# A change to a kernel

A Trainium2 kernel in raw Bass. Each change is traced through the code before it is run; then its result is given, and at the end why.

## The inputs

The reference program's inputs, by name, type and shape:

~~~text
x: float32 [4, 64, 256, 256]
L0_conv_kw1: float32 [1, 1, 8, 8, 2]
L0_conv_kw2: float32 [1, 1, 8, 8, 2]
L0_conv_qw1: float32 [1, 1, 8, 8, 2]
L0_conv_qw2: float32 [1, 1, 8, 8, 2]
L0_conv_vw1: float32 [1, 1, 8, 8, 2]
L0_conv_vw2: float32 [1, 1, 8, 8, 2]
L0_conv_mix_w1: float32 [1, 1, 32, 32, 2]
L0_conv_mix_w2: float32 [1, 1, 32, 32, 2]
L0_conv_mix_bias: float32 [1]
L0_conv_mix_skip_w: float32 [1, 1]
L0_conv_mix_skip_b: float32 [1]
L0_conv_mix_norm_w: float32 [1]
L0_conv_mix_norm_b: float32 [1]
L0_conv_norm1_w: float32 [1]
L0_conv_norm1_b: float32 [1]
L0_conv_an_w: float32 [1]
L0_conv_an_b: float32 [1]
L0_conv_norm2_w: float32 [1]
L0_conv_norm2_b: float32 [1]
L0_conv_mon_w: float32 [1]
L0_conv_mon_b: float32 [1]
~~~

## The kernel

This version passes the check below. Parts that the changes do not touch are left out, as marked.

~~~python
import numpy as np
from contextlib import ExitStack
import concourse.bass as bass
from concourse import mybir
B, IMGS, H, W = 4, 64, 256, 256
GROUPS, GW = 32, 8
HC = WC = 2
NU, NV = 64, 32
LU, LV = 17, 8
LOW = LU * LV
U0 = 8
PAIRS, QUADS, NG = IMGS // 2, IMGS // 4, IMGS // 8
TABLES = 17
LAG = 3
RING = 4
QRING = 8
AHEAD = 8
HALVED = (0, PAIRS - 2, PAIRS - 1)
SPLIT = 5
WARM = (2, 4)
PIECES = ((0, 2), (2, 2 * SPLIT), (2 * SPLIT, QUADS))
EPS = 1e-5
LOGIT_SCALE = float(64 * 64) * 64.0
SCALARS = 9
SC_N1W, SC_N1B, SC_AW, SC_N2W, SC_K, SC_MW, SC_OW, SC_AB, SC_OB = range(SCALARS)
U_ORDER = np.concatenate([np.arange(-8, 9), np.arange(9, 32), np.arange(-32, -8)])
def place(image):
    return 4 * (image // 4) + 2 * (image % 2) + image // 2 % 2
def tables():
# ... lines 30 to 44 left out
    inv_h = np.tile(np.stack([np.cos(ang(u, h)), -np.sin(ang(u, h))], 1), (2, 1, 1))
    v, w = np.arange(NV), np.arange(W)
    both = np.where(v == 0, 1, 2)[:, None]
    inv_w = np.tile(np.concatenate([both * np.cos(ang(v, w)), -both * np.sin(ang(v, w))]), (2, 1))
# ... lines 49 to 54 left out
    row, col = p[:, None], np.arange(32)[None, :]
# ... lines 56 to 65 left out
def spectral_block(nc, x, mix_re, mix_im, mix_mirror, low_w, low_mix, scalars,
                   t_fwd, t_w, t_inv_h, t_inv_w, t_group, t_eye, t_side, t_pair, t_mirror, t_turn, t_rows, t_sel, out):
    F32 = mybir.dt.float32
    ALU = mybir.AluOpType
    ACT = mybir.ActivationFunctionType
    AX = mybir.AxisListType
    MUL, ADD, SUB = ALU.mult, ALU.add, ALU.subtract
    ctx = ExitStack()
    with ctx:
        def sb(name, shape, dt=F32):
            return ctx.enter_context(nc.sbuf_tensor(name, shape, dt))
        def sem(name):
            return ctx.enter_context(nc.semaphore(name))
        X = sb("X", [128, IMGS, HC, W])
        Y = sb("Y", [128, WC, 2, IMGS, NU])
        SQ = sb("SQ", [128, RING, HC * W])
        T = sb("T", [128, 4, W])
        QP = sb("QP", [128, QRING, GROUPS])
        FWD = sb("FWD", [128, HC, 128])
        GWT = sb("GWT", [128, WC, 2, 2, NV])
        GWR = sb("GWR", [128, WC, 2, 2, NV])
        TURN = sb("TURN", [128, 128])
        INVH = sb("INVH", [128, 2, H])
        INVW = sb("INVW", [128, W])
        GROUP = sb("GROUP", [128, 16])
        EYE = sb("EYE", [IMGS, IMGS])
        SIDE = sb("SIDE", [IMGS, 128])
        PAIR = sb("PAIR", [IMGS, PAIRS])
        ROWS = sb("ROWS", [128, 10])
        MIRROR = sb("MIRROR", [128, 32])
        SEL = sb("SEL", [128, GROUPS])
        ONES = sb("ONES", [128, 128])
        SC = sb("SC", [128, SCALARS])
        KK = sb("KK", [128, 6])
        LW = sb("LW", [IMGS, 3, 2, LOW])
        LM = sb("LM", [IMGS, 2, LOW])
        OLOW = sb("OLOW", [IMGS, LOW])
        MIX = sb("MIX", [128, 2, NV])
        OMEGA = sb("OMEGA", [128, NV])
        FP = sb("FP", [128, 32])
        SCL = sb("SCL", [128, PAIRS])
        BIA = sb("BIA", [128, PAIRS])
        C2 = sb("C2", [128, IMGS])
        ALPHA = sb("ALPHA", [128, 2, 8, GROUPS])
        STA = sb("STA", [IMGS, 64])
        MR = sb("MR", [128, 6, GROUPS])
        MW = sb("MW", [128, 3, WC])
        SUMS = sb("SUMS", [128, 3])
        IM = sb("IM", [IMGS, 36])
        Xf = X[:, :, :, :].rearrange("p i a w -> p i (a w)")
        S = Y[:, 0, 0, :, :].rearrange("p (q t j) n -> p q t j n", t=2, j=2)
        sqf = SQ[0:IMGS, :, :].rearrange("p a n -> p (a n)")
        low3 = lambda ap, r: ap.rearrange("p (r n) -> p r n", r=r)
        QKV = sqf[:, 0:6 * LOW].rearrange("p (n r k) -> p n r k", n=3, r=2)
        TMP = sqf[:, 6 * LOW:10 * LOW].rearrange("p (n r k) -> p n r k", n=2, r=2)
        ZT, ZT0 = SQ[:, 0, :], SQ[0:64, 1, 0:IMGS]
        XL = low3(sqf[:, 10 * LOW:12 * LOW], 2)
        AT = low3(sqf[:, 12 * LOW:15 * LOW], 3)
        tf = T[0:IMGS, :, :].rearrange("p a n -> p (a n)")
        PR = tf[:, 0:2 * IMGS].rearrange("p (n i) -> p n i", n=2)
        XL2 = tf[:, 128:128 + 2 * LOW]
        EARLY = tf[:, 400:528]
        XO = low3(tf[:, 400:400 + 2 * LOW], 2)
        OWN, TOT, PAD = (T[:, 2, :][:, 160 + 32 * 0:224], T[:, 3, 0:64], T[:, 3, 64:128])
        late = Y[0:IMGS, 1, 1, :, :].rearrange("p i u -> p (i u)")
        A, MA, D = (low3(late[:, 64 * i:64 * i + 2 * LOW], 2) for i in (16, 24, 32))
        EI = late[:, 64 * 32 + 2 * LOW:64 * 32 + 2 * LOW + IMGS]
        spare = Y[:, 0, 1, 20:24, :].rearrange("p i u -> p (i u)")
        RC, E2 = spare[0:IMGS, 0:96], spare[0:IMGS, 96:160]
        FPH = spare[:, 160:224]
# ... lines 136 to 139 left out
        MRE, MIM, MMIR = af[:, 0:NV], af[:, NV:2 * NV], af[:, 2 * NV:2 * NV + 2]
        QT = Y[:, 1, 1, 0:8, :]
# ... lines 142 to 144 left out
        def bank(name):
            return ctx.enter_context(nc.psum_tensor(name, [128, 512], F32))
# ... lines 147 to 149 left out
        psB = bank("psB")
# ... lines 151 to 153 left out
        psA, psQ = psT[1], psP[0]
# ... lines 155 to 170 left out
        link = sem("link")
# ... lines 172 to 186 left out
        logits_made = sem("logits_made")
        max_made = sem("max_made")
        exp_made = sem("exp_made")
        probs_made = sem("probs_made")
        probs_turned = sem("probs_turned")
        probs_kept = sem("probs_kept")
        att_made = sem("att_made")
        att_squared = sem("att_squared")
        att_kept = sem("att_kept")
        raw_made = sem("raw_made")
# ... lines 197 to 201 left out
        mode_weighted = sem("mode_weighted")
        products = sem("products")
        turned = sem("turned")
        energy_sum = sem("energy_sum")
        var_made = sem("var_made")
        root_made = sem("root_made")
        coef_made = sem("coef_made")
        coef_spread = sem("coef_spread")
        scl_kept = sem("scl_kept")
        c2_kept = sem("c2_kept")
        d_made = sem("d_made")
        d_turned = sem("d_turned")
        d_added = sem("d_added")
        s_ready = sem("s_ready")
        alpha_made = sem("alpha_made")
        one_added = sem("one_added")
        vector_alpha = sem("vector_alpha")
# ... lines 219 to 223 left out
        def by_vector(b, i):
            return b == B - 1 and i % 4 == 3 and i >= 16
        def scaled_by_pool(b, n):
            return 64 * b + n - (max(n // 4 - 4, 0) if b == B - 1 else 0)
        def second(b):
            return LAG if b < B - 1 else 1
        def out_bank(b, n):
            return (psP + [psB])[n % 4]
        def second_bank(b):
            return psY[1] if b < B - 1 else psY[0]
        def coef_bank(b, part):
            return second_bank(b) if part else psT[1]
        def low_bank(b, part):
            return second_bank(b) if part else psB
        def factors(n):
            q = n // 4 - 4
            return psY[1][:, GROUPS * q:GROUPS * q + 1] if q < 6 else psY[0][:, GROUPS * (q - 6):GROUPS * (q - 6) + 1]
        def image(nb, n):
            return AHEADx[n // 4][:, n % 4, :, :] if nb and n < AHEAD else X[:, n, :, :]
        def flat_image(nb, n):
            return AHEADf[n // 4][:, n % 4, :] if nb and n < AHEAD else Xf[:, n, :]
        def image_in(nb, n):
            return (ahead_in[n // 4], 16 * nb) if nb and n < AHEAD else (loaded(n), 16 * nb + 16)
        def loaded(n):
            return load_first[n // 2] if n % 2 == 0 and n // 2 in HALVED else load_done[n // 2]
        def over(ap, dims):
            return bass.AP(ap.tensor, ap.offset, [list(ap.ap[0])] + dims)
        x_v = x.rearrange("b c (p a) w -> b p c (a w)", a=HC)
# ... lines 252 to 254 left out
        def _(sp):
            def load_images(nb, n0, n1, done):
                sp.dma_start(Xf[:, n0:n1, :], x_v[nb, :, n0:n1, :]).then_inc(done, 16)
            def store_images(b, n0, n1, done):
                sp.wait_ge(out_made, 64 * b + n1)
                sp.dma_start(out_v[b, :, n0:n1, :], Xf[:, n0:n1, :]).then_inc(done, 16)
            def load(nb, q):
                if q in HALVED:
                    load_images(nb, 2 * q, 2 * q + 1, load_first[q])
                    load_images(nb, 2 * q + 1, 2 * q + 2, load_done[q])
                else:
                    load_images(nb, 2 * q, 2 * q + 2, load_done[q])
            def reload(nb, q):
                if q in HALVED:
                    sp.wait_ge(store_first[q], 16 * nb)
                    load_images(nb, 2 * q, 2 * q + 1, load_first[q])
                    sp.wait_ge(store_done[q], 16 * nb)
                    load_images(nb, 2 * q + 1, 2 * q + 2, load_done[q])
                else:
                    sp.wait_ge(store_done[q], 16 * nb)
                    load_images(nb, 2 * q, 2 * q + 2, load_done[q])
            def store(b, q):
                if q in HALVED:
                    store_images(b, 2 * q, 2 * q + 1, store_first[q])
                    store_images(b, 2 * q + 1, 2 * q + 2, store_done[q])
                else:
                    store_images(b, 2 * q, 2 * q + 2, store_done[q])
# ... lines 282 to 292 left out
            def batch(b, more):
                if more:
                    sp.wait_ge(products, 8 * b + 5)
                    sp.dma_start(AHEADf[0], x_v[b + 1, :, 0:4, :]).then_inc(ahead_in[0], 16)
                    sp.wait_ge(energy_part, 10 * b + 8)
                    sp.dma_start(AHEADf[1], x_v[b + 1, :, 4:8, :]).then_inc(ahead_in[1], 16)
                for q in range(PAIRS):
                    store(b, q)
                    if more and q > AHEAD // 2:
                        reload(b + 1, q - 1)
                if more:
                    reload(b + 1, PAIRS - 1)
                    for q in range(AHEAD // 2):
                        reload(b + 1, q)
# ... lines 307 to 313 left out
        def _(pe):
            mm = nc.tensor.matmul
            def forward(nb, p):
                if not (isinstance(nb, int) and nb == 0 and p < 2):
                    pe.wait_ge(y_kept, 32 * nb + p - 1)
                for i in range(2):
                    pe.wait_ge(*image_in(nb, 2 * p + i))
                    for c in range(WC):
                        for a in range(HC):
                            last = mm(psY[p % 2][:, (2 * i + c) * 128:(2 * i + c + 1) * 128],
                                      image(nb, 2 * p + i)[:, a, c * 128:(c + 1) * 128], FWD[:, a, :],
                                      start=a == 0, stop=a == HC - 1)
                last.then_inc(y_made, 1)
            def add_squares(nb, k):
                if nb:
                    pe.wait_ge(t_kept, 32 * (nb - 1) + min(2 * (k + LAG + 1) + 2, 32))
                pe.wait_ge(q_summed, 64 * nb + 4 * k + 4)
                quad = QP[:, 4 * (k % 2):4 * (k % 2) + 4, :].rearrange("p i g -> p (i g)")
                mm(psS[:, k:k + 1], quad, ONES[:, 0:1], start=True, stop=True).then_inc(q_added, 1)
            def raw_modes(b, m, steps):
                for step in steps:
                    c, k = step // 2, step % 2
                    for t in range(2):
                        last = mm(psR[m % 2][64 * t:64 * t + 64, :], GWR[:, c, k, :, :].rearrange("p r v -> p (r v)"),
                                  Y[:, c, k, 16 * m + 8 * t:16 * m + 8 * t + 8, :],
                                  start=step == 0, stop=step == 3)
                    if step == 3:
                        last.then_inc(raw_made, 1)
            def turn_modes(b, m):
                if m:
                    pe.wait_ge(mode_weighted, 8 * b + 2 * m - 1)
                pe.wait_ge(raw_kept, 4 * b + m + 1)
                for pair in range(4):
                    for t in range(2):
                        rows = slice(64 * t, 64 * t + 64)
                        last = mm(over(psM[(2 * m + t) % 3][:, 64 * pair:64 * pair + 1], [[256, 2], [1, 64]]),
                                  raw_of(m)[rows, 128 * pair:128 * pair + 128], TURN[rows, :], start=True, stop=True)
                        if pair == 3:
                            last.then_inc(modes_made, 1)
# ... lines 353 to 378 left out
            def energy(b, part):
                pe.wait_ge(energy_part, 10 * b + (6, 10)[part])
                mm(coef_bank(b, part)[0:IMGS, 496:497], FPH, ONES[:, 0:1],
                   start=True, stop=True).then_inc(energy_sum, 1)
            def spread(b, part):
                pe.wait_ge(coef_made, 2 * b + part + 1)
                mm(coef_bank(b, part)[:, 320:416], SIDE[:, :], RC, start=True, stop=True)
                mm(coef_bank(b, part)[:, 416:480], ONES[0:IMGS, :], E2, start=True, stop=True).then_inc(coef_spread, 1)
            def turn_low(b, part):
                j0, j1 = (0, 4 * SPLIT) if part == 0 else (4 * SPLIT, 32)
                pe.wait_ge(d_made, 2 * b + part + 1)
                for r in range(2):
                    for v in range(LV):
                        vals = D[:, r, :].rearrange("p (u v) -> p u v", v=LV)[:, :, v]
                        col = LV * r + v
                        for h in range(2):
                            last = mm(low_bank(b, part)[64 * h:64 * h + LU, col:16 * (j1 - j0):16], vals, EI[:, 2 * j0 + h:2 * j1:2],
                                      start=True, stop=True)
                last.then_inc(d_turned, 1)
            def warm(n):
                for _ in range(n):
                    mm(psZ[0][:, 0:256], ONES[:, :], FWD[:, :, :].rearrange("p a n -> p (a n)"), start=True, stop=True)
            def attend(b):
# ... lines 402 to 425 left out
                mm(psZ[2][0:IMGS, 256:272], ZT0, MIRROR[0:64, 0:16], start=True, stop=True).then_inc(z_made, 1)
                raw_modes(b, 0, (1, 2, 3))
                raw_modes(b, 1, (0,))
                pe.wait_ge(qk_ready, b + 1)
                for n in range(8):
                    o, size = (72, 64) if n // 4 else (0, 72)
                    src = QKV[:, (n % 4) // 2, n % 2, o:o + size]
                    last = nc.tensor.transpose(psQ[0:size, 64 * n:64 * (n + 1)], src, EYE[:, :])
                last.then_inc(qk_turned, 1)
                turn_modes(b, 0)
                pe.wait_ge(qk_kept, 2 * b + 2)
                for n in range(4):
                    size, q, k = ((72, n, 2 + n), (64, 2 + n, 4 + n))[n // 2]
                    last = mm(psB[0:IMGS, 256:320], QT[0:size, q, :], QT[0:size, k, :], start=n == 0, stop=n == 3)
                last.then_inc(logits_made, 1)
                raw_modes(b, 1, (1, 2, 3))
                pe.wait_ge(probs_made, b + 1)
                nc.tensor.transpose(psB[0:IMGS, 320:384], PR[:, 0, :], EYE[:, :]).then_inc(probs_turned, 1)
                turn_modes(b, 1)
                pe.wait_ge(probs_kept, b + 1)
                mm(psA[0:IMGS, 0:2 * LOW], PR[:, 1, :], QKV[:, 2, :, :].rearrange("p r n -> p (r n)"),
                   start=True, stop=True).then_inc(att_made, 1)
                raw_modes(b, 2, (0, 1, 2, 3))
                raw_modes(b, 3, (0,))
                turn_modes(b, 2)
                energy(b, 0)
                raw_modes(b, 3, (1, 2, 3))
                spread(b, 0)
                turn_low(b, 0)
                turn_modes(b, 3)
                inverse_h(b, 0)
            def produce(b, more):
# ... lines 458 to 503 left out
        def _(act):
            def keep_y(nb, p):
                act.wait_ge(y_made, 32 * nb + p + 1)
                i0 = place(2 * p)
                nc.scalar.activation(Y[:, :, :, i0:i0 + 3:2, :].rearrange("p c k i u -> p i (c k) u"),
                                     psY[p % 2][:, :].rearrange("p (i n u) -> p i n u", i=2, u=NU), ACT.Copy)\
                    .then_inc(y_kept, 1)
            def square(nb, n):
                act.wait_ge(*image_in(nb, n))
                if not (isinstance(nb, int) and nb == 0 and n < RING):
                    act.wait_ge(q_summed, 64 * nb + n - RING + 1)
                nc.scalar.activation(SQ[:, n % RING, :], flat_image(nb, n), ACT.Square).then_inc(squared, 1)
            def keep_raw(b, m):
                act.wait_ge(raw_made, 4 * b + m + 1)
                nc.scalar.activation(raw_of(m), psR[m % 2][:, :], ACT.Copy).then_inc(raw_kept, 1)
            def mode_powers(b, g):
                act.wait_ge(modes_made, 8 * b + g + 1)
                nc.scalar.activation(pow_of(g), psM[g % 3][:, 0:256].rearrange("p (j n) -> p j n", j=4),
                                     ACT.Square).then_inc(powers, 1)
            def turn(q0, q1, v1):
                nc.scalar.activation(S[:, q0:q1, 1, :, 0:v1], S[:, q0:q1, 0, :, NV:NV + v1], ACT.Copy)
                return nc.scalar.activation(S[:, q0:q1, 1, :, NV:NV + v1], S[:, q0:q1, 0, :, 0:v1], ACT.Copy, scale=-1.0)
            def turn_group(b, g):
                act.wait_ge(products, 8 * b + g + 1)
                turn(2 * g, 2 * g + 2, NV).then_inc(turned, 1)
            def keep_t(b, p):
                if p in (0, 4 * SPLIT):
                    act.wait_ge(scl_kept, 4 * b + (2 if p == 0 else 4))
                act.wait_ge(t_made, 16 * b + p // 2 + 1)
                if p >= 4:
                    act.wait_ge(synth_made, 64 * b + 2 * p - 6)
                nc.scalar.activation(T[:, p % 4, :], psT[p % 2][:, 0:H], ACT.Identity,
                                     bias=BIA[:, p:p + 1], scale=SCL[:, p:p + 1]).then_inc(t_kept, 1)
            def vector_alphas(b, part):
                if part == 0:
                    act.wait_ge(mode_weighted, 8 * b + 8)
                else:
                    act.wait_ge(d_added, 6 * b + 6)
                    act.wait_ge(powers, 8 * b + 8)
                for i in ((19, 23, 27, 31, 35, 39), (43, 47, 51, 55, 59, 63))[part]:
                    last = nc.scalar.activation(over(factors(i), [[1, GROUPS]]), MR[:, 5, :], ACT.Identity,
                                                bias=ONES[:, 0:1], scale=C2[:, place(i):place(i) + 1])
                last.then_inc(vector_alpha, 1)
            def add_one(b, g):
                act.wait_ge(alpha_made, 8 * b + g + 1)
                al = ALPHA[:, g % 2, :, :].rearrange("p i g -> p (i g)")
                nc.scalar.activation(al, al, ACT.Identity, bias=ONES[:, 0:1], scale=1.0).then_inc(one_added, 1)
            def root(b, part):
                act.wait_ge(var_made, 2 * b + part + 1)
                nc.scalar.activation(IM[:, 29:30], IM[:, 28:29], ACT.Sqrt).then_inc(root_made, 1)
            def low_piece(b, n):
                act.wait_ge(d_added, 6 * b + 2 * n + 2)
                turn(*PIECES[n], LV).then_inc(s_ready, 1)
            def attend(b):
                act.wait_ge(gvar_made, b + 1)
                nc.scalar.activation(MR[:, 4, :], MR[:, 3, :], ACT.Sqrt).then_inc(groot_made, 1)
                act.wait_ge(z_raw, 2 * b + 1)
                nc.scalar.activation(ZT.rearrange("p (n i) -> p n i", n=8),
                                     psZ[0][:, :].rearrange("p (i n) -> p n i", n=8), ACT.Copy).then_inc(z_kept, 1)
                act.wait_ge(z_raw, 2 * b + 2)
                nc.scalar.activation(ZT0, psZ[1][0:64, 0:IMGS], ACT.Copy).then_inc(z_kept, 1)
                act.wait_ge(ivar_made, 3 * b + 1)
                nc.scalar.activation(IM[:, 5:6], IM[:, 4:5], ACT.Sqrt).then_inc(iroot_made, 1)
                keep_raw(b, 0)
                act.wait_ge(qk_turned, b + 1)
                for n in range(2):
                    size = (72, 64)[n]
                    nc.scalar.activation(QT[0:size, 4 * n:4 * n + 4, :].rearrange("p n i -> p (n i)"),
                                         psQ[0:size, 256 * n:256 * (n + 1)], ACT.Copy).then_inc(qk_kept, 1)
                mode_powers(b, 0)
                act.wait_ge(max_made, b + 1)
                nc.scalar.activation(PR[:, 0, :], psB[0:IMGS, 256:320], ACT.Exp, bias=IM[:, 8:9],
                                     scale=LOGIT_SCALE, accum_out=IM[:, 9:10]).then_inc(exp_made, 1)
                mode_powers(b, 1)
                keep_raw(b, 1)
                act.wait_ge(probs_turned, b + 1)
                nc.scalar.activation(PR[:, 1, :], psB[0:IMGS, 320:384], ACT.Copy).then_inc(probs_kept, 1)
                nc.scalar.activation(IM[:, 21:22], IM[:, 20:21], ACT.Sqrt)
                mode_powers(b, 2)
                act.wait_ge(att_made, b + 1)
                nc.scalar.activation(QKV[:, 0, :, :].rearrange("p r n -> p (r n)"), psA[0:IMGS, 0:2 * LOW], ACT.Square,
                                     accum_out=IM[:, 18:19])
                nc.scalar.activation(QKV[:, 1, 0, 0:2 * LU], psA[0:IMGS, 0:2 * LOW:LV], ACT.Square,
                                     accum_out=IM[:, 19:20]).then_inc(att_squared, 1)
                nc.scalar.activation(A.rearrange("p r n -> p (r n)"), psA[0:IMGS, 0:2 * LOW], ACT.Copy).then_inc(att_kept, 1)
                turn_group(b, 0)
                for m in range(2):
                    act.wait_ge(ivar_made, 3 * b + 2 + m)
                    nc.scalar.activation(IM[:, 5 + 17 * m:6 + 17 * m], IM[:, 4:5], ACT.Sqrt).then_inc(iroot_made, 1)
                keep_raw(b, 2)
                turn_group(b, 1)
                for g in range(3, SPLIT):
                    mode_powers(b, g)
                    turn_group(b, g - 1)
                turn_group(b, SPLIT - 1)
                root(b, 0)
                mode_powers(b, SPLIT)
                keep_raw(b, 3)
                add_one(b, 0)
                low_piece(b, 0)
                mode_powers(b, SPLIT + 1)
                keep_t(b, 0)
                keep_t(b, 1)
                low_piece(b, 1)
                turn_group(b, SPLIT)
            def produce(b, more):
                for u in range(QUADS + (LAG if more else 0)):
# ... lines 611 to 614 left out
                    if u == 0:
                        mode_powers(b, SPLIT + 2)
                    if u < 2 * NG - 2 and u % 2 == 0:
                        add_one(b, u // 2 + 1)
# ... lines 619 to 622 left out
                    if u == second(b) + 4:
                        act.wait_ge(d_made, 2 * b + 2)
                    if u == second(b) + 5:
                        low_piece(b, 2)
# ... lines 627 to 641 left out
        def _(pool):
            P = nc.gpsimd
            n_table = [0]
            def setup(ins):
                ins.then_inc(setup_pool, 1)
                n_table[0] += 1
                pool.wait_ge(setup_pool, n_table[0])
            def table(out, a, s1, s2, op0, op1=None):
                return P.tensor_scalar(out, a, s1, s2, op0) if op1 is None else \
                    P.tensor_scalar(out, a, s1, s2, op0, op1)
            def scalar_tables():
                k, mw = SC[:, SC_K:SC_K + 1], SC[:, SC_MW:SC_MW + 1]
                setup(P.tensor_tensor(KK[:, 0:1], mw, SC[:, SC_OW:SC_OW + 1], MUL))
                setup(P.tensor_tensor(KK[:, 0:1], KK[:, 0:1], SC[:, SC_N2W:SC_N2W + 1], MUL))
                setup(P.tensor_tensor(KK[:, 1:2], k, k, MUL))
                setup(P.tensor_tensor(KK[:, 2:3], KK[:, 0:1], k, MUL))
                setup(P.tensor_tensor(KK[:, 3:4], mw, mw, MUL))
                setup(table(KK[:, 3:4], KK[:, 3:4], EPS, None, ADD))
                setup(table(KK[:, 4:5], k, 2.0, None, MUL))
                setup(P.tensor_tensor(KK[:, 5:6], SC[:, SC_AB:SC_AB + 1], SC[:, SC_OB:SC_OB + 1], ADD))
# ... lines 662 to 682 left out
            def low_tables():
# ... lines 684 to 709 left out
                setup(P.memset(LW[:, 2, :, 8 * LV:8 * LV + 1], 0.0))
                P.memset(IM[:, 0:1], 0.0).then_inc(setup_done, 1)
            def weigh(b, g):
                pool.wait_ge(powers, 8 * b + g + 1)
                v = pow_of(g).rearrange("p j (r v) -> p j r v", r=2)
                P.tensor_tensor(v, v, over(OMEGA[:, 0:1], [[0, 4], [0, 2], [1, NV]]), MUL).then_inc(powers_weighted, 1)
            def add_products(b, g):
                pool.wait_ge(mode_weighted, 8 * b + g + 1)
                w = weighted_of(g)
                P.tensor_tensor(S[:, 2 * g:2 * g + 2, 0, :, :].rearrange("p q j n -> p q (j n)"),
                                w[:, 0, :].rearrange("p (q n) -> p q n", q=2),
                                w[:, 1, :].rearrange("p (q n) -> p q n", q=2), ADD).then_inc(products, 1)
            def alphas(b, g):
                if g in (0, SPLIT):
                    pool.wait_ge(c2_kept, 2 * b + 1 + (g > 0))
                P.tensor_tensor(ALPHA[:, g % 2, :, :], over(MR[:, 5, 0:1], [[0, 8], [1, GROUPS]]),
                                over(C2[:, 8 * g:8 * g + 1], [[1, 8], [0, GROUPS]]), MUL).then_inc(alpha_made, 1)
            def scale_x(b, i):
                if b and i < AHEAD:
                    pool.wait_ge(loaded(i), 16 * b + 16)
                v = X[:, i, :, :].rearrange("p a (g j) -> p a g j", j=GW)
                al = over(ALPHA[:, i // 8 % 2, place(i) % 8, 0:1], [[0, HC], [1, GROUPS], [0, GW]])
                P.tensor_tensor(v, v, al, MUL).then_inc(x_scaled, 1)
            def batch(b):
                for g in range(SPLIT + 1):
                    weigh(b, g)
                    if g == SPLIT:
                        alphas(b, 0)
                    add_products(b, g)
                behind = {2: SPLIT + 1, 8 if b < B - 1 else 3: SPLIT + 2}
                for g in range(NG):
                    pool.wait_ge(one_added, 8 * b + g + 1)
                    for i in range(8 * g, 8 * g + 8):
                        if i == 8 * g and g < NG - 1:
                            if b or g:
                                pool.wait_ge(x_scaled, scaled_by_pool(b, 8 * g))
                            alphas(b, g + 1)
                        if i == 4 * LAG + 12 and b < B - 1:
                            pool.wait_ge(coef_made, 2 * b + 2)
                        if i in behind:
                            weigh(b, behind[i])
                            add_products(b, behind[i])
                        if not by_vector(b, i):
                            scale_x(b, i)
            pool.wait_ge(setup_vec, 3)
            pool.wait_ge(tables_in, 16 * TABLES)
            scalar_tables()
            mixer_tables()
# ... lines 758 to 761 left out
        def _(dve):
            V = nc.vector
            class Chain:
                n = 0
            def wait_link():
                dve.wait_ge(link, Chain.n)
            def do(ins):
                ins.then_inc(link, 1)
                Chain.n += 1
            def step(ins):
                do(ins)
                wait_link()
            def tt(out, a, b, op):
                return V.tensor_tensor(out, a, b, op)
            def ts(out, a, s1, s2, op0, op1=None):
                return V.tensor_scalar(out, a, s1, s2, op0) if op1 is None else \
                    V.tensor_scalar(out, a, s1, s2, op0, op1)
            def stt(out, a, s, b, op0, op1):
                return V.scalar_tensor_tensor(out=out, in0=a, scalar=s, in1=b, op0=op0, op1=op1)
            def dot(out, a, b, scale, total):
                return V.tensor_tensor_reduce(out=out, in0=a, in1=b, scale=scale, scalar=0.0, op0=MUL, op1=ADD,
                                              accum_out=total)
            DUMP = TMP[:, 0, :, :]
            im = lambda n: IM[:, n:n + 1]
            kk = lambda n: KK[0:IMGS, n:n + 1]
            sc = lambda n: SC[0:IMGS, n:n + 1]
            n_setup = [0]
            def setup(ins):
                ins.then_inc(setup_vec, 1)
                n_setup[0] += 1
                dve.wait_ge(setup_vec, n_setup[0])
            setup(V.memset(ONES[:, :], 1.0))
            setup(V.memset(IM[:, :], 0.0))
            setup(V.memset(FP[:, :], 0.0))
            def sum_squares(nb, p):
                k = p // 2
                if p % 2 == 0 and not (isinstance(nb, int) and nb == 0 and k < 2):
                    dve.wait_ge(q_added, 16 * nb + k - 1)
                for n in (2 * p, 2 * p + 1):
                    dve.wait_ge(squared, 64 * nb + n + 1)
                    V.tensor_reduce(QP[:, 4 * (k % 2) + place(n) % 4, :],
                                    SQ[:, n % RING, :].rearrange("p (a g j) -> p g a j", a=HC, j=GW),
                                    AX.XY, ADD).then_inc(q_summed, 1)
            def weigh_modes(b, g):
                dve.wait_ge(powers, 8 * b + g + 1)
                tt(weighted_of(g).rearrange("p t (n v) -> p t n v", v=NV),
                   psM[g % 3][:, :].rearrange("p (t n v) -> p t n v", t=2, v=NV),
                   over(MIX[:, 0, 0:1], [[NV, 2], [0, 8], [1, NV]]), MUL).then_inc(mode_weighted, 1)
            def fold_powers(b, g):
                dve.wait_ge(powers_weighted, 8 * b + g + 1)
                V.tensor_reduce(FP[:, 4 * g:4 * g + 4], pow_of(g), AX.X, ADD).then_inc(energy_part, 1)
            def attend(b):
                dve.wait_ge(y_kept, 32 * b + 32)
# ... lines 815 to 820 left out
                tt(PAD.rearrange("p (k i) -> p k i", i=4), over(psS[:, 0:1], [[1, 16], [0, 4]]),
                   over(ROWS[:, 6:7], [[0, 16], [1, 4]]), MUL).then_inc(pad_made, 1)
                dve.wait_ge(totals_made, b + 1)
                n_g = 1.0 / (IMGS * H * GW)
# ... lines 825 to 827 left out
                step(tt(v, q, v, SUB))
                ts(ve, v, 0.0, EPS, ALU.max, ADD).then_inc(gvar_made, 1)
                dve.wait_ge(groot_made, b + 1)
                step(V.reciprocal(r, rt))
# ... lines 832 to 841 left out
                for c in range(WC):
                    ts(Y[:, c, 0, :, U0], Y[:, c, 0, :, U0], MW[:, 2, c:c + 1], None, SUB).then_inc(scaled_w, 1)
                do(V.tensor_copy(STA[:, :], psSta[0:IMGS, 0:64]))
                step(tt(q, r, m, MUL))
                ST, Q = STA[:, 0:32], STA[:, 32:64]
# ... lines 847 to 860 left out
                step(tt(im(2), im(1), im(2), SUB))
                ts(im(4), im(2), 0.0, EPS, ALU.max, ADD).then_inc(ivar_made, 1)
                dve.wait_ge(iroot_made, 3 * b + 1)
                step(V.reciprocal(im(6), im(5)))
# ... lines 865 to 876 left out
                def weights(n0, n1):
                    n, dst, t = n1 - n0, QKV[:, n0:n1, :, :], TMP[:, 0:n1 - n0, :, :]
                    do(tt(dst, over(LW[:, n0, 0, 0:1], [[2 * LOW, n], [0, 2], [1, LOW]]),
                          over(AT[:, 1, 0:1], [[0, n], [LOW, 2], [1, LOW]]), MUL))
                    do(tt(t, over(LW[:, n0, 1, 0:1], [[2 * LOW, n], [0, 2], [1, LOW]]),
                          over(AT[:, 0, 0:1], [[0, n], [LOW, 2], [1, LOW]]), MUL))
                    wait_link()
                    return tt(dst, dst, t, ADD)
                weights(0, 2).then_inc(qk_ready, 1)
                dve.wait_ge(qk_ready, b + 1)
                do(weights(2, 3))
                do(ts(XL2, XL.rearrange("p r n -> p (r n)"), 2.0, None, MUL))
                do(tt(XO, XL, over(OLOW[:, 0:1], [[0, 2], [1, LOW]]), MUL))
                wait_link()
                do(ts(XL2[:, ::LV], XL2[:, ::LV], 0.5, None, MUL))
                do(dot(DUMP, XO, XL, 1.0, im(26)))
                for k in range(2):
                    p = 64 * k + NV
                    row = INVW[p:p + 1, :].rearrange("p (g j) -> p g j", j=GW)
                    do(V.tensor_copy(row, over(MR[p:p + 1, 1, 0:32], [[1, 32], [0, GW]])))
                weigh_modes(b, 0)
                dve.wait_ge(logits_made, b + 1)
                step(V.tensor_reduce(im(7), psB[0:IMGS, 256:320], AX.X, ALU.max))
                ts(im(8), im(7), -LOGIT_SCALE, None, MUL).then_inc(max_made, 1)
                fold_powers(b, 0)
                dve.wait_ge(exp_made, b + 1)
                step(V.reciprocal(im(10), im(9)))
                ts(PR[:, 0, :], PR[:, 0, :], im(10), None, MUL).then_inc(probs_made, 1)
                weigh_modes(b, 1)
                fold_powers(b, 1)
                dve.wait_ge(att_squared, b + 1)
                step(stt(im(11), im(18), 2.0, im(19), MUL, SUB))
                ts(im(4), im(11), EPS, None, ADD).then_inc(ivar_made, 1)
                dve.wait_ge(att_kept, b + 1)
                do(dot(DUMP, A, low3(XL2, 2), 2.0, im(15)))
                weigh_modes(b, 2)
                dve.wait_ge(iroot_made, 3 * b + 2)
                step(V.reciprocal(im(13), im(5)))
                step(ts(im(13), im(13), sc(SC_AW), None, MUL))
                step(stt(im(14), im(11), im(13), im(15), MUL, ADD))
                step(stt(im(14), im(14), im(13), im(2), MUL, ADD))
                ts(im(4), im(14), 0.0, EPS, ALU.max, ADD).then_inc(ivar_made, 1)
                do(ts(im(17), im(14), 0.0, kk(1), ALU.max, MUL))
                do(dot(DUMP, A, XO, 2.0, im(27)))
                do(dot(TMP[:, 1, :, :], QKV[:, 0, :, :], over(OLOW[:, 0:1], [[0, 2], [1, LOW]]), 1.0, im(30)))
                wait_link()
                step(stt(im(30), im(30), im(13), im(27), MUL, ADD))
                step(stt(im(30), im(30), im(13), im(26), MUL, ADD))
                do(ts(im(30), im(30), im(17), None, ADD))
                dve.wait_ge(iroot_made, 3 * b + 3)
                step(V.reciprocal(im(16), im(22)))
                do(ts(im(23), im(16), kk(2), None, MUL))
                step(ts(im(24), im(16), sc(SC_N2W), None, MUL))
                do(ts(im(24), im(24), im(24), kk(3), MUL, MUL))
                do(ts(im(25), im(23), im(0), -1.0, MUL, MUL))
                fold_powers(b, 2)
                weigh_modes(b, 3)
                d2 = TMP[:, 1, :, :]
                low_w = lambda r: over(LM[:, r, 0:1], [[0, 2], [1, LOW]])
                do(tt(MA, A, low_w(0), MUL))
                do(tt(d2, A[:, ::-1, :], low_w(1), MUL))
                wait_link()
                for r, op in enumerate((SUB, ADD)):
                    do(tt(MA[:, r, :], MA[:, r, :], d2[:, r, :], op))
                fold_powers(b, 3)
                for g in range(4, SPLIT):
                    weigh_modes(b, g)
                    fold_powers(b, g)
                wait_link()
                halve_energies(b, 0)
                deviations(b, 0)
                do(ts(EI, EYE[:, :], im(13), None, MUL))
                coefficients(b, 0)
                low_outputs(b)
                keep_spread(b, 0)
                weigh_modes(b, SPLIT)
                add_low(b, 0)
                add_low(b, 1)
                fold_powers(b, SPLIT)
                weigh_modes(b, SPLIT + 1)
                fold_powers(b, SPLIT + 1)
            def halve_energies(b, part):
                dve.wait_ge(energy_part, 10 * b + (5, 9)[part])
                tt(FPH.rearrange("p (j h) -> p j h", h=2), over(FP[:, 0:1], [[1, 32], [0, 2]]), over(ROWS[:, 4:5], [[0, 32], [1, 2]]), MUL)\
                    .then_inc(energy_part, 1)
            def deviations(b, part):
                dve.wait_ge(energy_sum, 2 * b + part + 1)
                step(ts(im(28), coef_bank(b, part)[0:IMGS, 496:497], im(30), 0.0, ADD, ALU.max))
                ts(im(28), im(28), im(24), EPS * EPS, MUL, ADD).then_inc(var_made, 1)
            def coefficients(b, part):
                dve.wait_ge(root_made, 2 * b + part + 1)
                step(V.reciprocal(im(31), im(29)))
                do(ts(im(32), im(31), im(23), 1.0, MUL, ADD))
                do(ts(im(33), im(31), im(25), kk(5), MUL, ADD))
                do(ts(RC[:, 0:32], PAIR[:, :], im(31), im(16), MUL, MUL))
                wait_link()
                do(ts(im(34), im(32), im(29), im(22), MUL, MUL))
                do(ts(RC[:, 32:64], PAIR[:, :], im(33), None, MUL))
                do(ts(RC[:, 64:96], PAIR[:, :], im(32), None, MUL))
                step(ts(E2, EYE[:, :], im(32), None, MUL))
                V.memset(im(35), 0.0).then_inc(coef_made, 1)
            def low_outputs(b):
                stt(D, A, im(34), MA, MUL, ADD).then_inc(d_made, 1)
            def keep_spread(b, part):
                p0, p1 = ((0, 4 * SPLIT), (4 * SPLIT, PAIRS))[part]
                ps = coef_bank(b, part)
                dve.wait_ge(coef_spread, 2 * b + part + 1)
                do(ts(BIA[:, p0:p1], ps[:, 352 + p0:352 + p1], ROWS[:, 1:2], None, MUL))
                ts(SCL[:, p0:p1], ps[:, 320 + p0:320 + p1], ROWS[:, 0:1], None, MUL).then_inc(scl_kept, 1)
                wait_link()
                stt(BIA[:, p0:p1], ps[:, 384 + p0:384 + p1], ROWS[:, 2:3], BIA[:, p0:p1], MUL, ADD).then_inc(scl_kept, 1)
                V.tensor_copy(C2[:, 2 * p0:2 * p1], ps[:, 416 + 2 * p0:416 + 2 * p1]).then_inc(c2_kept, 1)
            def add_low(b, n):
                q0, q1 = PIECES[n]
                base = 0 if n < 2 else q0
                dve.wait_ge(d_turned, 2 * b + 1 + (n > 1))
                dve.wait_ge(products, 8 * b + q1 // 2)
                for h in range(2):
                    rows = slice(64 * h, 64 * h + LU)
                    s = S[rows, q0:q1, 0, :, :].rearrange("p q j (r v) -> p q (j r) v", r=2)[:, :, :, 0:LV]
                    d = low_bank(b, n > 1)[rows, 32 * (q0 - base):32 * (q1 - base)].rearrange("p (q n v) -> p q n v", n=4, v=LV)
                    tt(s, s, d, ADD).then_inc(d_added, 1)
            def finish(b, n):
                v = Xf[:, n, :]
                if by_vector(b, n):
                    dve.wait_ge(vector_alpha, 1 + (n >= 40))
                    xs = X[:, n, :, :].rearrange("p a (g j) -> p a g j", j=GW)
                    step(tt(xs, xs, over(factors(n), [[0, HC], [1, GROUPS], [0, GW]]), MUL))
                else:
                    dve.wait_ge(x_scaled, scaled_by_pool(b, n) + 1)
                dve.wait_ge(synth_made, 64 * b + n + 1)
                tt(v, v, out_bank(b, n)[:, :], ADD).then_inc(out_made, 1)
            def produce(b, more):
                for u in range(QUADS + (LAG if more else 0)):
# ... lines 1011 to 1026 left out
            def second_part(b, u, more):
                if u == second(b):
                    deviations(b, 1)
                if u == second(b) + (2 if more else 1):
                    coefficients(b, 1)
                if u == second(b) + 3:
                    keep_spread(b, 1)
                    low_outputs(b)
                if u == second(b) + 4:
                    add_low(b, 2)
            for p in range(PAIRS):
                sum_squares(0, p)
            dve.wait_ge(tables_in, 16 * TABLES)
            dve.wait_ge(setup_done, 1)
# ... lines 1041 to 1043 left out
def kernel(x, L0_conv_kw1, L0_conv_kw2, L0_conv_qw1, L0_conv_qw2, L0_conv_vw1, L0_conv_vw2, L0_conv_mix_w1,
# ... lines 1045 to 1049 left out
    def low(w1, w2):
        w1, w2 = np.asarray(w1)[0, 0], np.asarray(w2)[0, 0]
        rows = np.concatenate([w2, w1, np.zeros((1,) + w1.shape[1:], w1.dtype)])
        return rows.transpose(2, 0, 1).reshape(-1)
    low_w = np.concatenate([low(L0_conv_qw1, L0_conv_qw2), low(L0_conv_kw1, L0_conv_kw2),
                            low(L0_conv_vw1, L0_conv_vw2)])
# ... lines 1056 to 1060 left out
    twice = lambda t: np.ascontiguousarray(np.tile(t, (2, 1)))
# ... lines 1062 to 1073 left out
    args = [nc.dram_tensor(n, a.shape, mybir.dt.from_np(a.dtype), kind="ExternalInput").ap()
            for n, a in arrays.items()]
    out = nc.dram_tensor("out", (B, IMGS, H, W), mybir.dt.float32, kind="ExternalOutput").ap()
# ... lines 1077 to 1080 left out
~~~

## The check

Each version is built for the chip and then run in the instruction-level simulator with its race detector on. The run must end, and the outputs must be finite and agree with the reference within bounds. A version can fail by a data race, a semaphore race, a deadlock, NaN or inf, wrong values, a read of memory that it has not written, or a refusal by the build. The simulator fills memory that was never written with NaN and refuses most reads of bytes that still belong to an earlier tile.

## Change 1, to the kernel above

~~~diff
--- before.py
+++ after.py
@@ -209,6 +209,7 @@
         coef_spread = sem("coef_spread")
         scl_kept = sem("scl_kept")
         c2_kept = sem("c2_kept")
+        low_mixed = sem("low_mixed")
         d_made = sem("d_made")
         d_turned = sem("d_turned")
         d_added = sem("d_added")
@@ -438,14 +439,16 @@
                     size, q, k = ((72, n, 2 + n), (64, 2 + n, 4 + n))[n // 2]
                     last = mm(psB[0:IMGS, 256:320], QT[0:size, q, :], QT[0:size, k, :], start=n == 0, stop=n == 3)
                 last.then_inc(logits_made, 1)
-                raw_modes(b, 1, (1, 2, 3))
+                raw_modes(b, 1, (1,))
                 pe.wait_ge(probs_made, b + 1)
                 nc.tensor.transpose(psB[0:IMGS, 320:384], PR[:, 0, :], EYE[:, :]).then_inc(probs_turned, 1)
-                turn_modes(b, 1)
                 pe.wait_ge(probs_kept, b + 1)
                 mm(psA[0:IMGS, 0:2 * LOW], PR[:, 1, :], QKV[:, 2, :, :].rearrange("p r n -> p (r n)"),
                    start=True, stop=True).then_inc(att_made, 1)
-                raw_modes(b, 2, (0, 1, 2, 3))
+                raw_modes(b, 1, (2, 3))
+                raw_modes(b, 2, (0,))
+                turn_modes(b, 1)
+                raw_modes(b, 2, (1, 2, 3))
                 raw_modes(b, 3, (0,))
                 turn_modes(b, 2)
                 energy(b, 0)
@@ -564,6 +567,7 @@
                 nc.scalar.activation(ZT0, psZ[1][0:64, 0:IMGS], ACT.Copy).then_inc(z_kept, 1)
                 act.wait_ge(ivar_made, 3 * b + 1)
                 nc.scalar.activation(IM[:, 5:6], IM[:, 4:5], ACT.Sqrt).then_inc(iroot_made, 1)
+                nc.scalar.activation(IM[:, 21:22], IM[:, 20:21], ACT.Exp)
                 keep_raw(b, 0)
                 act.wait_ge(qk_turned, b + 1)
                 for n in range(2):
@@ -574,31 +578,36 @@
                 act.wait_ge(max_made, b + 1)
                 nc.scalar.activation(PR[:, 0, :], psB[0:IMGS, 256:320], ACT.Exp, bias=IM[:, 8:9],
                                      scale=LOGIT_SCALE, accum_out=IM[:, 9:10]).then_inc(exp_made, 1)
-                mode_powers(b, 1)
-                keep_raw(b, 1)
-                act.wait_ge(probs_turned, b + 1)
-                nc.scalar.activation(PR[:, 1, :], psB[0:IMGS, 320:384], ACT.Copy).then_inc(probs_kept, 1)
                 nc.scalar.activation(IM[:, 21:22], IM[:, 20:21], ACT.Sqrt)
-                mode_powers(b, 2)
+                for k in range(2):
+                    p = 64 * k + NV
+                    nc.scalar.activation(INVW[p:p + 1, :].rearrange("p (g j) -> p g j", j=GW),
+                                         over(MR[p:p + 1, 1, 0:32], [[1, 32], [0, GW]]), ACT.Copy)
                 act.wait_ge(att_made, b + 1)
                 nc.scalar.activation(QKV[:, 0, :, :].rearrange("p r n -> p (r n)"), psA[0:IMGS, 0:2 * LOW], ACT.Square,
                                      accum_out=IM[:, 18:19])
                 nc.scalar.activation(QKV[:, 1, 0, 0:2 * LU], psA[0:IMGS, 0:2 * LOW:LV], ACT.Square,
                                      accum_out=IM[:, 19:20]).then_inc(att_squared, 1)
-                nc.scalar.activation(A.rearrange("p r n -> p (r n)"), psA[0:IMGS, 0:2 * LOW], ACT.Copy).then_inc(att_kept, 1)
-                turn_group(b, 0)
-                for m in range(2):
+                mode_powers(b, 1)
+                def norm_root(m):
                     act.wait_ge(ivar_made, 3 * b + 2 + m)
                     nc.scalar.activation(IM[:, 5 + 17 * m:6 + 17 * m], IM[:, 4:5], ACT.Sqrt).then_inc(iroot_made, 1)
+                norm_root(0)
+                turn_group(b, 0)
+                keep_raw(b, 1)
+                nc.scalar.activation(A.rearrange("p r n -> p (r n)"), psA[0:IMGS, 0:2 * LOW], ACT.Copy).then_inc(att_kept, 1)
+                norm_root(1)
+                mode_powers(b, 2)
+                turn_group(b, 1)
+                mode_powers(b, 3)
                 keep_raw(b, 2)
-                turn_group(b, 1)
-                for g in range(3, SPLIT):
-                    mode_powers(b, g)
-                    turn_group(b, g - 1)
-                turn_group(b, SPLIT - 1)
+                turn_group(b, 2)
+                mode_powers(b, 4)
                 root(b, 0)
+                turn_group(b, 3)
                 mode_powers(b, SPLIT)
                 keep_raw(b, 3)
+                turn_group(b, 4)
                 add_one(b, 0)
                 low_piece(b, 0)
                 mode_powers(b, SPLIT + 1)
@@ -719,6 +728,15 @@
                 P.tensor_tensor(S[:, 2 * g:2 * g + 2, 0, :, :].rearrange("p q j n -> p q (j n)"),
                                 w[:, 0, :].rearrange("p (q n) -> p q n", q=2),
                                 w[:, 1, :].rearrange("p (q n) -> p q n", q=2), ADD).then_inc(products, 1)
+            def mix_low(b):
+                d2 = TMP[:, 1, :, :]
+                low_w = lambda r: over(LM[:, r, 0:1], [[0, 2], [1, LOW]])
+                pool.wait_ge(att_kept, b + 1)
+                P.tensor_tensor(MA, A, low_w(0), MUL).then_inc(low_mixed, 1)
+                P.tensor_tensor(d2, A[:, ::-1, :], low_w(1), MUL).then_inc(low_mixed, 1)
+                pool.wait_ge(low_mixed, 4 * b + 2)
+                for r, op in enumerate((SUB, ADD)):
+                    P.tensor_tensor(MA[:, r, :], MA[:, r, :], d2[:, r, :], op).then_inc(low_mixed, 1)
             def alphas(b, g):
                 if g in (0, SPLIT):
                     pool.wait_ge(c2_kept, 2 * b + 1 + (g > 0))
@@ -731,11 +749,19 @@
                 al = over(ALPHA[:, i // 8 % 2, place(i) % 8, 0:1], [[0, HC], [1, GROUPS], [0, GW]])
                 P.tensor_tensor(v, v, al, MUL).then_inc(x_scaled, 1)
             def batch(b):
-                for g in range(SPLIT + 1):
+                for g in range(2):
                     weigh(b, g)
-                    if g == SPLIT:
-                        alphas(b, 0)
                     add_products(b, g)
+                mix_low(b)
+                weigh(b, 2)
+                add_products(b, 2)
+                weigh(b, 3)
+                weigh(b, 4)
+                add_products(b, 3)
+                add_products(b, 4)
+                weigh(b, SPLIT)
+                alphas(b, 0)
+                add_products(b, SPLIT)
                 behind = {2: SPLIT + 1, 8 if b < B - 1 else 3: SPLIT + 2}
                 for g in range(NG):
                     pool.wait_ge(one_added, 8 * b + g + 1)
@@ -782,6 +808,7 @@
                 return V.tensor_tensor_reduce(out=out, in0=a, in1=b, scale=scale, scalar=0.0, op0=MUL, op1=ADD,
                                               accum_out=total)
             DUMP = TMP[:, 0, :, :]
+            ATT = low3(psA[0:IMGS, 0:2 * LOW], 2)
             im = lambda n: IM[:, n:n + 1]
             kk = lambda n: KK[0:IMGS, n:n + 1]
             sc = lambda n: SC[0:IMGS, n:n + 1]
@@ -885,31 +912,25 @@
                 weights(0, 2).then_inc(qk_ready, 1)
                 dve.wait_ge(qk_ready, b + 1)
                 do(weights(2, 3))
+                dve.wait_ge(logits_made, b + 1)
+                step(V.tensor_reduce(im(7), psB[0:IMGS, 256:320], AX.X, ALU.max))
+                ts(im(8), im(7), -LOGIT_SCALE, None, MUL).then_inc(max_made, 1)
                 do(ts(XL2, XL.rearrange("p r n -> p (r n)"), 2.0, None, MUL))
+                dve.wait_ge(exp_made, b + 1)
+                step(V.reciprocal(im(10), im(9)))
+                ts(PR[:, 0, :], PR[:, 0, :], im(10), None, MUL).then_inc(probs_made, 1)
                 do(tt(XO, XL, over(OLOW[:, 0:1], [[0, 2], [1, LOW]]), MUL))
+                dve.wait_ge(probs_turned, b + 1)
+                V.tensor_copy(PR[:, 1, :], psB[0:IMGS, 320:384]).then_inc(probs_kept, 1)
                 wait_link()
                 do(ts(XL2[:, ::LV], XL2[:, ::LV], 0.5, None, MUL))
                 do(dot(DUMP, XO, XL, 1.0, im(26)))
-                for k in range(2):
-                    p = 64 * k + NV
-                    row = INVW[p:p + 1, :].rearrange("p (g j) -> p g j", j=GW)
-                    do(V.tensor_copy(row, over(MR[p:p + 1, 1, 0:32], [[1, 32], [0, GW]])))
                 weigh_modes(b, 0)
-                dve.wait_ge(logits_made, b + 1)
-                step(V.tensor_reduce(im(7), psB[0:IMGS, 256:320], AX.X, ALU.max))
-                ts(im(8), im(7), -LOGIT_SCALE, None, MUL).then_inc(max_made, 1)
-                fold_powers(b, 0)
-                dve.wait_ge(exp_made, b + 1)
-                step(V.reciprocal(im(10), im(9)))
-                ts(PR[:, 0, :], PR[:, 0, :], im(10), None, MUL).then_inc(probs_made, 1)
-                weigh_modes(b, 1)
-                fold_powers(b, 1)
                 dve.wait_ge(att_squared, b + 1)
                 step(stt(im(11), im(18), 2.0, im(19), MUL, SUB))
                 ts(im(4), im(11), EPS, None, ADD).then_inc(ivar_made, 1)
-                dve.wait_ge(att_kept, b + 1)
-                do(dot(DUMP, A, low3(XL2, 2), 2.0, im(15)))
-                weigh_modes(b, 2)
+                wait_link()
+                do(dot(DUMP, ATT, low3(XL2, 2), 2.0, im(15)))
                 dve.wait_ge(iroot_made, 3 * b + 2)
                 step(V.reciprocal(im(13), im(5)))
                 step(ts(im(13), im(13), sc(SC_AW), None, MUL))
@@ -917,8 +938,8 @@
                 step(stt(im(14), im(14), im(13), im(2), MUL, ADD))
                 ts(im(4), im(14), 0.0, EPS, ALU.max, ADD).then_inc(ivar_made, 1)
                 do(ts(im(17), im(14), 0.0, kk(1), ALU.max, MUL))
-                do(dot(DUMP, A, XO, 2.0, im(27)))
-                do(dot(TMP[:, 1, :, :], QKV[:, 0, :, :], over(OLOW[:, 0:1], [[0, 2], [1, LOW]]), 1.0, im(30)))
+                do(dot(DUMP, ATT, XO, 2.0, im(27)))
+                do(dot(QKV[:, 1, :, :], QKV[:, 0, :, :], over(OLOW[:, 0:1], [[0, 2], [1, LOW]]), 1.0, im(30)))
                 wait_link()
                 step(stt(im(30), im(30), im(13), im(27), MUL, ADD))
                 step(stt(im(30), im(30), im(13), im(26), MUL, ADD))
@@ -929,25 +950,19 @@
                 step(ts(im(24), im(16), sc(SC_N2W), None, MUL))
                 do(ts(im(24), im(24), im(24), kk(3), MUL, MUL))
                 do(ts(im(25), im(23), im(0), -1.0, MUL, MUL))
-                fold_powers(b, 2)
-                weigh_modes(b, 3)
-                d2 = TMP[:, 1, :, :]
-                low_w = lambda r: over(LM[:, r, 0:1], [[0, 2], [1, LOW]])
-                do(tt(MA, A, low_w(0), MUL))
-                do(tt(d2, A[:, ::-1, :], low_w(1), MUL))
-                wait_link()
-                for r, op in enumerate((SUB, ADD)):
-                    do(tt(MA[:, r, :], MA[:, r, :], d2[:, r, :], op))
-                fold_powers(b, 3)
-                for g in range(4, SPLIT):
-                    weigh_modes(b, g)
+                fold_powers(b, 0)
+                weigh_modes(b, 1)
+                weigh_modes(b, 2)
+                for g in range(1, SPLIT):
                     fold_powers(b, g)
                 wait_link()
                 halve_energies(b, 0)
+                weigh_modes(b, 3)
                 deviations(b, 0)
                 do(ts(EI, EYE[:, :], im(13), None, MUL))
                 coefficients(b, 0)
-                low_outputs(b)
+                low_outputs(b, 0)
+                weigh_modes(b, 4)
                 keep_spread(b, 0)
                 weigh_modes(b, SPLIT)
                 add_low(b, 0)
@@ -975,7 +990,9 @@
                 do(ts(RC[:, 64:96], PAIR[:, :], im(32), None, MUL))
                 step(ts(E2, EYE[:, :], im(32), None, MUL))
                 V.memset(im(35), 0.0).then_inc(coef_made, 1)
-            def low_outputs(b):
+            def low_outputs(b, part):
+                if part == 0:
+                    dve.wait_ge(low_mixed, 4 * b + 4)
                 stt(D, A, im(34), MA, MUL, ADD).then_inc(d_made, 1)
             def keep_spread(b, part):
                 p0, p1 = ((0, 4 * SPLIT), (4 * SPLIT, PAIRS))[part]
@@ -1031,7 +1048,7 @@
                     coefficients(b, 1)
                 if u == second(b) + 3:
                     keep_spread(b, 1)
-                    low_outputs(b)
+                    low_outputs(b, 1)
                 if u == second(b) + 4:
                     add_low(b, 2)
             for p in range(PAIRS):
~~~

### Trace

1. The hunks in order.
 - New semaphore `low_mixed`.
 - PE `attend`: `raw_modes(b, 1, ...)` is split, the attention matmul into psA moves earlier, and `turn_modes(b, 1)` moves after `raw_modes(b, 2, (0,))`.
 - ACT `attend`: an extra Exp into IM[:, 21:22]; INVW rows written by ACT; the probs copy removed; `A` copied after `keep_raw(b, 1)`; `turn_group(b, 3)` and `turn_group(b, 4)` now issued after `root(b, 0)`.
 - Pool: `mix_low` writes MA and TMP[:, 1]; weigh/add order changed.
 - DVE: `ATT` view of psA; probs copied by DVE; fewer interleaved weighs; two dots read `ATT`; one dump goes to QKV[:, 1]; the MA work is removed; `low_outputs(b, part)` waits on `low_mixed`.

2. Can the new PE order overwrite live psR or psM? psR[0] is rewritten for m=2 after `turn_modes(b, 0)` waited raw_kept 4b+1. psR[1] is rewritten for m=3 after `turn_modes(b, 1)` waited 4b+2. Groups use psM[g % 3]: m=1 reuses bank 0, m=2 banks 1 and 2, m=3 banks 0 and 1. The waits on mode_weighted are 8b+1, 8b+3 and 8b+5. ACT keeps `mode_powers` 0,1 before `keep_raw(b, 1)`, 2,3 before `keep_raw(b, 2)`, and 4,5 before `keep_raw(b, 3)`. Closed by `pe.wait_ge(raw_kept, 4 * b + m + 1)`.

3. Is there a wait cycle? For b=0, max_made leads to exp_made, probs_made, probs_turned, probs_kept (DVE) and att_made. ACT gives att_squared, then powers 2. DVE raises ivar_made 2, ACT answers iroot_made 2; `turn_group(b, 0)` needs products 1, which needs mode_weighted 1, issued before DVE waits att_squared.
 `keep_raw(b, 1)` gives raw_kept 2, and PE turns groups 2 and 3. DVE raises ivar_made 3 without needing `A`, thanks to `ATT`. Pool weighs 3 and 4 before `add_products(b, 3)`, so folds 1 to 4 do not need mode_weighted 4. energy_part reaches 5, then 6; PE energy, var_made, root_made, coef_made, d_made and mode_weighted 5 follow. No cycle appears.

4. Is `low_mixed` sound? All four increments per batch are Pool's; the in-Pool wait is 4b+2 before the in-place SUB/ADD, and DVE waits 4b+4. The mid wait matters, since the in-place SUB/ADD read and rewrite MA and read TMP[:, 1], which the two products before them write. Operands are SBUF. Closed by `pool.wait_ge(low_mixed, 4 * b + 2)`.

5. Do A, MA, D overwrite modes still to be read? A starts at image 16 and MA at image 24 of Y[:, 1, 1], both read by `raw_modes(b, 1, ...)` step 3. The A copy follows `keep_raw(b, 1)`, which waits raw_made 4b+2; MA follows att_kept. D and EI at image 32 onwards follow energy_sum, issued by PE after `raw_modes(b, 2, ...)`. Closed.

6. Are the moved reads legal? INVW rows start at partitions 32 and 96 (NV=32). MR was written by DVE before max_made. `ATT` is one PSUM input per DVE dot, the other being SBUF. QKV[:, 1] as a dump is taken after att_squared, and K's readers are finished. The readers of INVW and the buffers behind `weighted_of`, `pow_of`, `raw_of` are left out and not judged.

7. psA is now read by two engines. ACT's `A` copy waits on keep_raw only, while DVE's `dot(DUMP, ATT, ...)` waits att_squared and its link. `norm_root(0)` waits ivar_made, raised just before the first dot, and nothing orders that dot with the later copy. The Trainium skill's PSUM page says ScalarE and VectorE reads of one bank and quadrant collide, even read against read. This is a possible bank conflict depending on timing; whether the checker flags two reads is not settled here.

8. What did the old position of `turn_group` protect? `turn` reads `S[:, q0:q1, 0, :, NV:NV + v1]` and `S[:, q0:q1, 0, :, 0:v1]` on all partitions. `add_low` does `tt(s, s, d, ADD)` in place on S slot t=0, columns 0:8 and 32:40, rows 0:17 and 64:81. PIECES[1] is (2, 10), so `add_low(b, 1)` covers q 2 to 9, which are groups 1 to 4. `turn_group(b, 4)` reads q 8 and 9 of the same slot: the bytes overlap.
 Formerly turn_groups 0 to 4 all preceded `root(b, 0)` on ACT, and DVE waited root_made in `coefficients(b, 0)` before any `add_low`. That was the order.

9. Which order remains in the new code? ACT now runs root, turn_group 3, mode_powers 5, keep_raw 3, turn_group 4. For group 3, `weigh_modes(b, SPLIT)` on DVE waits powers 8b+6, incremented by mode_powers 5 after turn_group 3; ACT's queue is strict FIFO, so group 3 has a cover of sorts.
 For group 4, the DVE waits before `add_low(b, 1)` include coef_spread 2b+1, powers 8b+6, d_turned 2b+1 and products 8b+5.
 - coef_spread and d_turned come from PE before `turn_modes(b, 3)`, so PE has not yet waited raw_kept 4b+4, and that value would precede turn_group 4 anyway.
 - products 8b+5 is Pool's write, the same event that releases turn_group 4.
 - powers 8b+6 precedes turn_group 4 on ACT.
 - `turned` is not waited by `add_low`.

10. Does anything on the ACT side wait for DVE there? `turn_group` waits only `products, 8 * b + g + 1`, which is 8b+5. So with b=0, products=5 releases both ACT's two reads of S[:, 8:10, 0] and DVE's in-place add. The order exists in neither direction. The later `low_piece(b, 1)` copies the low columns again, so the final value may be repaired, but the accesses remain unordered. It occurs in every batch.

11. Does `add_low(b, 0)` have the same trouble? It covers q 0 and 1, group 0, whose turn precedes root; closed by the root_made wait. Piece 2 is issued in `produce`, partly left out, and is not judged.

12. Ranking: the unordered read by `turn_group(b, 4)` against the write by `add_low(b, 1)` on S holds on every schedule. The psA overlap of ACT and DVE is a possible second fault of the same kind, met earlier if flagged. No deadlock or unwritten read was found. The forecast is a data race.

Verdict before the run: it fails with a data race (chance of passing: 7 in 100).

### Result

The version failed with a data race.

~~~text
PsumBankConflict: PSUM bank conflict (core 0): Activation READ(psT1) and the earlier DVE READ(psT1) both use PSUM bank 3, partitions 0-31, and nothing orders them: the earlier instruction is DVE instruction #129 and engine Activation is only synchronized with DVE instructions through #128.
Prior Instruction I-6846 : DVE TENSOR_TENSOR_REDUCE wait:S[link]>=46 out=[dt.float32@SQ_set+816:[[2048, 64], [1, 272]], dt.float32@IM_set+15:[[36, 64], [1, 1]]] in=[dt.float32@psT1_set:[[512, 64], [1, 272]], dt.float32@T_set+128:[[1024, 64], [1, 272]], 0, 2] isa_opcode=174 verify=True op_name=TENSOR_TENSOR_REDUCE rd1_en=True subdim=0 shape=CustomDveShape.TTSS imm2=0.0 row=1 perf_max=0 stateful=False 
Current Instruction I-4416 : ACT Activation out=[dt.float32@Y_set+13312:[[16384, 64], [1, 272]]] in=[dt.float32@psT1_set:[[512, 64], [1, 272]], 0, 1, 0] func=ActivationFunctionType.Copy  update:S[att_kept]++1
~~~

## Trying a fix

Step 7 found it: DVE #129 is `dot(DUMP, ATT, low3(XL2, 2), 2.0, im(15))`, the `att_kept` copy reads the same bank, and #128 raised `ivar_made`. The `im(27)` dot is equally exposed. Steps 8 to 10 give the S race, mended too.

~~~diff
--- before.py
+++ after.py
@@ -596,6 +596,6 @@
                 turn_group(b, 0)
                 keep_raw(b, 1)
+                norm_root(1)
                 nc.scalar.activation(A.rearrange("p r n -> p (r n)"), psA[0:IMGS, 0:2 * LOW], ACT.Copy).then_inc(att_kept, 1)
-                norm_root(1)
                 mode_powers(b, 2)
                 turn_group(b, 1)
@@ -606,7 +606,7 @@
                 root(b, 0)
                 turn_group(b, 3)
+                turn_group(b, 4)
                 mode_powers(b, SPLIT)
                 keep_raw(b, 3)
-                turn_group(b, 4)
                 add_one(b, 0)
                 low_piece(b, 0)
@@ -931,5 +931,6 @@
                 ts(im(4), im(11), EPS, None, ADD).then_inc(ivar_made, 1)
                 wait_link()
-                do(dot(DUMP, ATT, low3(XL2, 2), 2.0, im(15)))
+                step(dot(DUMP, ATT, low3(XL2, 2), 2.0, im(15)))
+                do(dot(DUMP, ATT, XO, 2.0, im(27)))
                 dve.wait_ge(iroot_made, 3 * b + 2)
                 step(V.reciprocal(im(13), im(5)))
@@ -939,5 +940,4 @@
                 ts(im(4), im(14), 0.0, EPS, ALU.max, ADD).then_inc(ivar_made, 1)
                 do(ts(im(17), im(14), 0.0, kk(1), ALU.max, MUL))
-                do(dot(DUMP, ATT, XO, 2.0, im(27)))
                 do(dot(QKV[:, 1, :, :], QKV[:, 0, :, :], over(OLOW[:, 0:1], [[0, 2], [1, LOW]]), 1.0, im(30)))
                 wait_link()
~~~

Both dots now finish before the link wait ahead of the third `ivar_made`, which `norm_root(1)` awaits before the copy. Group 4 is turned before the `powers` increment that DVE awaits ahead of `add_low(b, 1)`. Neither move closes a wait cycle: `weigh_modes(b, 4)` needs nothing later on ACT. The main risk is reuse of the buffers behind `pow_of` and `weighted_of`, whose definitions are left out; a pass is still likely. Chance of passing: 77 in 100.

The patched version passed the check.

The run confirms that the patched version passes in the simulator; it was not run on a chip. The psA order is a cure and keeps DVE's direct reads. The copy into `A`, and so Pool's `mix_low`, now starts only after `norm_root(1)`. The group 4 move gives up its place behind `keep_raw(b, 3)`; no run tested that hunk alone. That #128 raised `ivar_made` is inferred from the printed order.

## Why change 1 failed

The deciding rule is in the message and in the Trainium skill's PSUM page: two engines on one bank and quadrant need ordering, reads included. Before the change DVE waited `att_kept` and read SBUF `A`, so these dots never touched psA. If the reads overlapped on a chip, the page measures a `PSUM_COLLISION` and mostly wrong read data; whether these two overlap there was not tried.

The trace in hindsight. Step 7 found the reported pair and its missing order, but the trace put another fault first. Step 12's "a possible second fault" is too weak: no wait orders the pair, and the checker reports it first. The result settles step 7's doubt whether two reads are flagged. Its "depending on timing" holds for a chip; the message of the check objects only that "nothing orders them".

Steps 8 to 10 hold in the code, though no run reported that race: `add_low(b, 1)` waited `products` at 8b+5, the same count that released `turn_group(b, 4)`. Step 6 partly rested on left-out lines for MR.

To carry over. When a change lets another engine access a PSUM bank, find the waits that order its accesses with every other engine's accesses to that bank and quadrant, reads included.
